# Low-weight passes of the dynamic convolution paired through a second shifted feature image, with the feature-stacking work on the Vector, Scalar and GpSimd engines rearranged to feed it

A Trainium2 kernel in raw Bass, reviewed for correctness before it was run.

## The reference

~~~python
import numpy as np
import jax
import jax.numpy as jnp
def _softmax(x, axis=-1):
    return jax.nn.softmax(x, axis=axis)
def _gelu(x):
    return jax.nn.gelu(x, approximate=True)
def _silu(x):
    return jax.nn.silu(x)
def _sigmoid(x):
    return jax.nn.sigmoid(x)
def _layernorm(x, axis=-1, eps=1e-05):
    m = jnp.mean(x, axis=axis, keepdims=True)
    v = jnp.var(x, axis=axis, keepdims=True)
    return (x - m) / jnp.sqrt(v + eps)
def _scatter_add(tgt, idx, src, axis=0):
    return tgt.at[idx].add(src)
def _segment_sum(src, seg, n):
    return jax.ops.segment_sum(src, seg, n)
kernel_name = 'mk_conv_preact_d1_conv_nchw512_r2_c320a2'
def setup_inputs(seed: int=0):
    np.random.seed(seed)
    _w = jnp.asarray
    def _rec_inputs():
        import jax
        import jax.numpy as jnp
        _gk = jax.random.key(seed)
        x = -9.26e-05 + 0.9999 * jax.random.normal(jax.random.fold_in(_gk, 1), (32, 256, 48, 48), jnp.float32)
        return x
    x = _rec_inputs()
    def _L0_conv_setup():
        import jax, jax.numpy as jnp
        import numpy as np
        K = 3
        M = 4
        key = jax.random.key(seed)
        ks = jax.random.split(key, 10)
        N, C, H, W = (32, 256, 48, 48)
        Cm = C // M
        P = 256
        sc = 0.05
        x = jax.random.normal(ks[0], (N, C, H, W), jnp.float32)
        Wc = jax.random.normal(ks[1], (Cm, C), jnp.float32) * sc
        bc = jax.random.normal(ks[2], (Cm,), jnp.float32) * sc
        Wkk = jax.random.normal(ks[3], (K * K,), jnp.float32) * sc
        bkk = jax.random.normal(ks[4], (K * K,), jnp.float32) * sc
        Wck = jax.random.normal(ks[5], (Cm, 2), jnp.float32) * sc
        bck = jax.random.normal(ks[6], (Cm,), jnp.float32) * sc
        b_ad = jax.random.normal(ks[7], (Cm,), jnp.float32) * sc
        Wf = jax.random.normal(ks[8], (P, Cm), jnp.float32) * sc
        bf = jax.random.normal(ks[9], (P,), jnp.float32) * sc
        return {'x': x, 'Wc': Wc, 'bc': bc, 'Wkk': Wkk, 'bkk': bkk, 'Wck': Wck, 'bck': bck, 'b_ad': b_ad, 'Wf': Wf, 'bf': bf}
    _L0_conv_all = _L0_conv_setup()
    _L0_conv_in = {k: v for k, v in _L0_conv_all.items() if k in ('Wc', 'bc', 'Wkk', 'bkk', 'Wck', 'bck', 'b_ad', 'Wf', 'bf')}
    del _L0_conv_all
    return {'x': x, 'L0_conv_Wc': _L0_conv_in['Wc'], 'L0_conv_bc': _L0_conv_in['bc'], 'L0_conv_Wkk': _L0_conv_in['Wkk'], 'L0_conv_bkk': _L0_conv_in['bkk'], 'L0_conv_Wck': _L0_conv_in['Wck'], 'L0_conv_bck': _L0_conv_in['bck'], 'L0_conv_b_ad': _L0_conv_in['b_ad'], 'L0_conv_Wf': _L0_conv_in['Wf'], 'L0_conv_bf': _L0_conv_in['bf']}
def reference(x, L0_conv_Wc, L0_conv_bc, L0_conv_Wkk, L0_conv_bkk, L0_conv_Wck, L0_conv_bck, L0_conv_b_ad, L0_conv_Wf, L0_conv_bf):
    import jax
    import jax.numpy as jnp
    def _L0_conv_ref(x, Wc, bc, Wkk, bkk, Wck, bck, b_ad, Wf, bf):
        import jax, jax.numpy as jnp
        import numpy as np
        K = 3
        M = 4
        N, C, H, W = x.shape
        Cm = Wc.shape[0]
        k = K
        pad = (k - 1) // 2
        f = jax.nn.relu(jnp.einsum('oc,nchw->nohw', Wc, x) + bc[None, :, None, None])
        gk1 = jax.nn.relu(jnp.mean(x, axis=(2, 3)) @ Wc.T + bc)
        g_kern = (gk1[:, :, None] * Wkk[None, None, :] + bkk[None, None, :]).reshape(N, Cm, k, k)
        xm = x.reshape(N, C, k, H // k, k, W // k).max(axis=(3, 5))
        sk = jax.nn.relu(jnp.einsum('oc,nckl->nokl', Wc, xm) + bc[None, :, None, None])
        gs = jnp.stack([g_kern, sk], axis=2)
        dynW = jax.nn.relu(jnp.einsum('oj,ncjkl->nockl', Wck, gs) + bck[None, :, None, None, None])
        def conv_one(fn, wn):
            return jax.lax.conv_general_dilated(fn[None], wn, window_strides=(1, 1), padding=[(pad, pad), (pad, pad)])[0]
        y = jax.vmap(conv_one)(f, dynW) + b_ad[None, :, None, None]
        out = jnp.einsum('oc,nchw->nohw', Wf, y) + bf[None, :, None, None]
        return out
    def _gn(v, G=32, eps=1e-05):
        B_, C_, H_, W_ = v.shape
        g = v.reshape(B_, G, C_ // G, H_, W_)
        m = jnp.mean(g, axis=(2, 3, 4), keepdims=True)
        s = jnp.var(g, axis=(2, 3, 4), keepdims=True)
        return ((g - m) / jnp.sqrt(s + eps)).reshape(v.shape)
    def _ln_c(v, eps=1e-06):
        m = jnp.mean(v, axis=1, keepdims=True)
        s = jnp.var(v, axis=1, keepdims=True)
        return (v - m) / jnp.sqrt(s + eps)
    def _ln_t(v, eps=1e-05):
        m = jnp.mean(v, axis=-1, keepdims=True)
        s = jnp.var(v, axis=-1, keepdims=True)
        return (v - m) / jnp.sqrt(s + eps)
    def _to_tokens(v):
        B_, C_, H_, W_ = v.shape
        return v.reshape(B_, C_, H_ * W_).transpose(0, 2, 1)
    def _from_tokens(t, like):
        B_, C_, H_, W_ = like.shape
        return t.transpose(0, 2, 1).reshape(B_, C_, H_, W_)
    x = x + _L0_conv_ref(_gn(x), L0_conv_Wc, L0_conv_bc, L0_conv_Wkk, L0_conv_bkk, L0_conv_Wck, L0_conv_bck, L0_conv_b_ad, L0_conv_Wf, L0_conv_bf)
    return x
_drawn_inputs = setup_inputs
def setup_inputs(seed=0):
    import zlib
    import numpy as np
    out = dict(_drawn_inputs(seed))
    spreads = {}
    factors = {'L0_conv_bc': 4.168,
     'L0_conv_Wkk': 64.0,
     'L0_conv_bkk': 8.0,
     'L0_conv_b_ad': 8.0,
     'L0_conv_bf': 4.329}
    for name, (base, spread) in spreads.items():
        noise = np.random.default_rng([zlib.crc32(name.encode()), seed]).standard_normal(out[name].shape)
        drawn = base * np.exp(spread * noise) if base else spread * noise
        out[name] = jnp.asarray(drawn.astype(out[name].dtype))
    for name, factor in factors.items():
        out[name] = (out[name] * factor).astype(out[name].dtype)
    return out
~~~

## The kernel before

This version passed the check below.

~~~python
from contextlib import ExitStack
import numpy as np
import concourse.bass as bass
import concourse.mybir as mybir
from concourse.alu_op_type import AluOpType as ALU
ACT = mybir.ActivationFunctionType
F32 = mybir.dt.float32
F32R = mybir.dt.float32r
F16 = mybir.dt.float16
I32 = mybir.dt.int32
AX = mybir.AxisListType
P = 128
HALVES = 2
SIDE = 48
PIX = SIDE * SIDE
C = P * HALVES
CM = 64
K = 3
TAPS = K * K
BLOCK = SIDE // K
GROUP = 8
EPS = 1e-5
HROWS = SIDE // 2
HPIX = HROWS * SIDE
CHUNKS = 3
CROWS = HROWS // CHUNKS
CPIX = CROWS * SIDE
LEFT = 2
PITCH = LEFT + SIDE + 2
RING = 4
UNITS = 3
UPIX = PIX // UNITS
SLOTS = 3
MEAN, NEG = TAPS, TAPS + 1
FEATS = TAPS + 2
XN_BOUND = 136.0
F16_SAFE = 30000.0
EXPONENT_BITS = 0x7F800000
BANK = 512
CONV_BANKS = (0, 1)
UNIT_BANKS = (2, 4)
F_BANKS = (2, 3, 6)
STATS_BANK = 7
def wait(eng, sem, images, add=0, per=1):
    value = images * per + add
    if not isinstance(value, int) or value > 0:
        eng.wait_ge(sem, value)
def build(nc, x, wc_nat, wc_t, wf_t, bc, b_ad, bf, wkk, bkk, wck, bck, group_avg, out):
    N = x.shape[0]
    assert N % RING == 0 and N >= 3 * RING
    ctx = ExitStack()
    with ctx:
        def sb(name, shape, dt=F32):
            return ctx.enter_context(nc.sbuf_tensor(name, shape, dt))
        def sem(name):
            return ctx.enter_context(nc.semaphore(name))
        wcn = sb("wcn", [P, C])
        wct = sb("wct", [P, HALVES, P])
        wft = sb("wft", [P, HALVES, P])
        wf_hi = sb("wf_hi", [P, HALVES, P], F32R)
        wf_lo = sb("wf_lo", [P, HALVES, P], F32R)
        bcs = sb("bcs", [P, 1])
        bads = sb("bads", [P, 1])
        bfs = sb("bfs", [P, HALVES])
        out_bias = sb("out_bias", [P, HALVES])
        kk = sb("kk", [P, 2, TAPS])
        ck = sb("ck", [P, 3, CM])
        gavg = sb("gavg", [P, P])
        bnd = sb("bnd", [P, 16])
        X = sb("X", [P, RING, HALVES, PIX])
        RES = sb("RES", [P, 2, HALVES, PIX])
        unused = sb("unused", [P, 2, HALVES, PIX], mybir.dt.bfloat16)
        feats = sb("feats", [P, 2, HALVES, FEATS])
        proj_in = sb("proj_in", [P, 2, HALVES, FEATS])
        neg_mean = sb("neg_mean", [P, 2])
        sq = sb("sq", [P, 2])
        norm = sb("norm", [P, 2, 5])
        wcn_t = sb("wcn_t", [P, 2, HALVES, P])
        pool_g = sb("pool_g", [P, 2, TAPS])
        mean_act = sb("mean_act", [P, 2, TAPS + 1])
        f_bias = sb("f_bias", [P, 2])
        dyn_a = sb("dyn_a", [P, TAPS, CM])
        dyn_b = sb("dyn_b", [P, TAPS, CM])
        dyn_hi = sb("dyn_hi", [P, 2, TAPS, CM], F16)
        dyn_lo = sb("dyn_lo", [P, 2, TAPS, CM], F16)
        f32 = sb("f32", [P, 2, HROWS, SIDE])
        f_lo = sb("f_lo", [P, 2, HROWS, SIDE], F16)
        S = sb("S", [P, 2, SIDE + 2, PITCH], F16)
        Y = sb("Y", [P, 2, 2, HPIX], F32R)
        Yf = Y[:].bitcast(F32)
        ps = ctx.enter_context(nc.psum_tensor("ps", [P, 8, BANK], F32))
        pst = ps[:, STATS_BANK, :]
        const_in = sem("const_in")
        setup_dve = sem("setup_dve")
        pads_zero = sem("pads_zero")
        bound_all = sem("bound_all")
        bias_mm = sem("bias_mm")
        weights_ready = sem("weights_ready")
        loaded = [[sem(f"loaded_{b}_{t}") for t in range(HALVES)] for b in range(RING)]
        stored = [[sem(f"stored_{b}_{t}") for t in range(HALVES)] for b in range(2)]
        means = sem("means")
        maxima = sem("maxima")
        gmean_mm = sem("gmean_mm")
        neg_ready = sem("neg_ready")
        squares = sem("squares")
        gvar_mm = sem("gvar_mm")
        var_ready = sem("var_ready")
        std_ready = sem("std_ready")
        norm_step = sem("norm_step")
        wcn_ready = sem("wcn_ready")
        proj_mm = sem("proj_mm")
        relu_ready = sem("relu_ready")
        fbias_ready = sem("fbias_ready")
        gains_ready = sem("gains_ready")
        dyn_step = sem("dyn_step")
        dyn_ready = sem("dyn_ready")
        f_mm = sem("f_mm")
        f_evac = sem("f_evac")
        flo_ready = sem("flo_ready")
        f_moved = sem("f_moved")
        f_stacked = sem("f_stacked")
        conv_mm = sem("conv_mm")
        y_hi = sem("y_hi")
        y_lo = sem("y_lo")
        out_mm = sem("out_mm")
        result = sem("result")
        xd = x.rearrange("n (p t) f -> n p t f", t=HALVES)
        od = out.rearrange("n (p t) f -> n p t f", t=HALVES)
        DYN_STEPS, NORM_STEPS, OUT_UNITS = 5, 2, HALVES * UNITS
        CONSTS = 15
        def over_images(eng, step):
            for i in range(-2, RING):
                step(i, i % RING)
            with eng.Fori(1, N // RING - 1) as body:
                for u in range(RING):
                    step(body * RING + u, u)
            for i in range(N - RING, N + 1):
                step(i, i % RING)
        def inside(i):
            return not isinstance(i, int) or 0 <= i < N
        def wait_loaded(eng, i, u, t):
            b = (u + 2) % RING
            if isinstance(i, int):
                eng.wait_ge(loaded[b][t], 16 * ((i + 2) // RING + 1))
            else:
                eng.wait_ge(loaded[b][t], i * 4 + (4 * (2 - b) + 16))
        block = ctx.enter_context(nc.Block())
        @block.sync
        def _(sp):
            for lo in (0, CM):
                sp.dma_start(wcn[lo:lo + CM, :], wc_nat).then_inc(const_in, 16)
                sp.dma_start(wct[:, :, lo:lo + CM], wc_t).then_inc(const_in, 16)
                sp.dma_start(wft[lo:lo + CM, :, :], wf_t).then_inc(const_in, 16)
                sp.dma_start(bcs[lo:lo + CM, :], bc).then_inc(const_in, 16)
                sp.dma_start(bads[lo:lo + CM, :], b_ad).then_inc(const_in, 16)
            sp.dma_start(kk[:, 0, :], wkk).then_inc(const_in, 16)
            sp.dma_start(kk[:, 1, :], bkk).then_inc(const_in, 16)
            sp.dma_start(ck[:, 0:2, :], wck).then_inc(const_in, 16)
            sp.dma_start(ck[:, 2, :], bck).then_inc(const_in, 16)
            sp.dma_start(bfs[:], bf).then_inc(const_in, 16)
            for t in range(HALVES):
                sp.dma_start(X[:, 0, t, :], xd[0, :, t, :]).then_inc(loaded[0][t], 16)
            def step(i, u):
                prev, new = i - 1, i + 3
                for t in range(HALVES):
                    if inside(prev):
                        wait(sp, result, prev, UNITS * (t + 1), OUT_UNITS)
                    if inside(new):
                        sp.dma_start(X[:, (u - 1) % RING, t, :], xd[new, :, t, :]) \
                            .then_inc(loaded[(u - 1) % RING][t], 16)
                    if inside(prev):
                        sp.dma_start(od[prev, :, t, :], RES[:, (u - 1) % 2, t, :]) \
                            .then_inc(stored[(u - 1) % 2][t], 16)
            over_images(sp, step)
            for b in range(2):
                for t in range(HALVES):
                    sp.wait_ge(stored[b][t], 16 * (N // 2))
        @block.gpsimd
        def _(pool):
            nc.gpsimd.memset(feats[:], 0.0).then_inc(pads_zero, 1)
            nc.gpsimd.memset(S[:], 0.0).then_inc(pads_zero, 1)
            pool.wait_ge(setup_dve, 3)
            nc.gpsimd.partition_all_reduce(bnd[:, 2:3], bnd[:, 1:2], P, bass.bass_isa.ReduceOp.max) \
                .then_inc(bound_all, 1)
            pool.wait_ge(weights_ready, 1)
            def step(i, u):
                j, par = i + 1, (u + 1) % 2
                if not inside(j):
                    return
                wait(pool, gains_ready, j, 1)
                wait(pool, dyn_ready, j, 0, 2)
                w0 = ck[:, 0:1, :].to_broadcast([P, TAPS, CM])
                w1 = ck[:, 1:2, :].to_broadcast([P, TAPS, CM])
                b0 = ck[:, 2:3, :].to_broadcast([P, TAPS, CM])
                g = pool_g[:, par, :].unsqueeze(2).to_broadcast([P, TAPS, CM])
                s = mean_act[:, par, 0:TAPS].unsqueeze(2).to_broadcast([P, TAPS, CM])
                nc.gpsimd.tensor_tensor(dyn_a[:], w0, g, ALU.mult).then_inc(dyn_step, 1)
                nc.gpsimd.tensor_tensor(dyn_b[:], w1, s, ALU.mult).then_inc(dyn_step, 1)
                wait(pool, dyn_step, j, 2, DYN_STEPS)
                nc.gpsimd.tensor_tensor(dyn_a[:], dyn_a[:], dyn_b[:], ALU.add).then_inc(dyn_step, 1)
                wait(pool, dyn_step, j, 3, DYN_STEPS)
                nc.gpsimd.tensor_tensor(dyn_a[:], dyn_a[:], b0, ALU.add).then_inc(dyn_step, 1)
                wait(pool, dyn_step, j, 4, DYN_STEPS)
                wait(pool, f_evac, j, CHUNKS, CHUNKS)
                nc.gpsimd.tensor_tensor(f_lo[:, par], f32[:, par],
                                        S[:, par, 1:1 + HROWS, LEFT:LEFT + SIDE], ALU.subtract) \
                    .then_inc(flo_ready, 1)
                nc.gpsimd.tensor_scalar(dyn_b[:], dyn_a[:], 0.0, None, ALU.max).then_inc(dyn_step, 1)
                nc.gpsimd.tensor_scalar(dyn_hi[:, par], dyn_a[:], 0.0, None, ALU.max).then_inc(dyn_ready, 1)
                wait(pool, dyn_step, j, 5, DYN_STEPS)
                wait(pool, dyn_ready, j, 1, 2)
                nc.gpsimd.tensor_tensor(dyn_lo[:, par], dyn_b[:], dyn_hi[:, par], ALU.subtract) \
                    .then_inc(dyn_ready, 1)
            over_images(pool, step)
        @block.scalar
        def _(act):
            act.dma_start(gavg[:], group_avg).then_inc(const_in, 16)
            act.wait_ge(pads_zero, 2)
            def step(i, u):
                j, par = i + 1, (u + 1) % 2
                if inside(j):
                    wait(act, fbias_ready, j, 1)
                    for c in range(CHUNKS):
                        rows = slice(CROWS * c, CROWS * (c + 1))
                        src = ps[:, F_BANKS[c], 0:CPIX].rearrange("p (r w) -> p r w", w=SIDE)
                        wait(act, f_mm, j, c + 1, CHUNKS)
                        nc.scalar.activation(S[:, par, 1 + CROWS * c:1 + CROWS * (c + 1), LEFT:LEFT + SIDE],
                                             src, ACT.Relu, bias=f_bias[:, par:par + 1])
                        nc.scalar.activation(f32[:, par, rows, :], src, ACT.Relu,
                                             bias=f_bias[:, par:par + 1]).then_inc(f_evac, 1)
                s, sb_, spar = i + 2, (u + 2) % RING, u % 2
                if inside(s):
                    for t in range(HALVES):
                        wait_loaded(act, i, u, t)
                        nc.scalar.activation(unused[:, 0, t], X[:, sb_, t, :], ACT.Identity,
                                             scale=1.0 / PIX, accum_out=feats[:, spar, t, MEAN:MEAN + 1]) \
                            .then_inc(means, 1)
                def y_high(c):
                    wait(act, conv_mm, i, c + 1, CHUNKS)
                    for h in range(2):
                        lanes = slice(CM * h, CM * (h + 1))
                        nc.scalar.activation(Y[lanes, u % 2, h, CPIX * c:CPIX * (c + 1)],
                                             ps[lanes, CONV_BANKS[(CHUNKS * u + c) % 2], 0:CPIX],
                                             ACT.Copy).then_inc(y_hi, 1)
                if inside(i):
                    y_high(0)
                if inside(s):
                    wait(act, neg_ready, s, 1)
                    nc.scalar.activation(unused[:, 1].rearrange("p t f -> p (t f)"), X[:, sb_].rearrange("p t f -> p (t f)"), ACT.Square,
                                         bias=neg_mean[:, spar:spar + 1],
                                         accum_out=sq[:, spar:spar + 1]).then_inc(squares, 1)
                if inside(i):
                    y_high(1)
                if inside(s):
                    wait(act, var_ready, s, 1)
                    nc.scalar.activation(norm[:, spar, 1:2], norm[:, spar, 0:1], ACT.Sqrt) \
                        .then_inc(std_ready, 1)
                if inside(i):
                    y_high(2)
            over_images(act, step)
        @block.vector
        def _(dve):
            done = [0]
            def link(ins):
                done[0] += 1
                ins.then_inc(setup_dve, 1)
                dve.wait_ge(setup_dve, done[0])
            def pow2_below(col):
                c = bnd[:, col:col + 1].bitcast(I32)
                link(nc.vector.tensor_scalar(c, c, EXPONENT_BITS, None, ALU.bitwise_and))
            dve.wait_ge(const_in, 16 * (CONSTS + 1))
            dve.wait_ge(pads_zero, 2)
            link(nc.vector.tensor_reduce(bnd[:, 0:1], wcn[:], AX.X, ALU.add, apply_absolute_value=True))
            link(nc.vector.tensor_reduce(bnd[:, 15:16], bcs[:], AX.X, ALU.add, apply_absolute_value=True))
            link(nc.vector.scalar_tensor_tensor(out=bnd[:, 1:2], in0=bnd[:, 0:1], scalar=XN_BOUND,
                                                in1=bnd[:, 15:16], op0=ALU.mult, op1=ALU.add))
            dve.wait_ge(bound_all, 1)
            link(nc.vector.tensor_scalar(bnd[:, 3:4], bnd[:, 2:3], 1e-20, 1.0 / F16_SAFE, ALU.max, ALU.mult))
            link(nc.vector.reciprocal(bnd[:, 4:5], bnd[:, 3:4]))
            pow2_below(4)
            link(nc.vector.reciprocal(bnd[:, 5:6], bnd[:, 4:5]))
            link(nc.vector.tensor_reduce(bnd[:, 6:8], kk[:], AX.X, ALU.max, apply_absolute_value=True))
            link(nc.vector.tensor_reduce(bnd[:, 8:11], ck[:], AX.X, ALU.max, apply_absolute_value=True))
            link(nc.vector.scalar_tensor_tensor(out=bnd[:, 11:12], in0=bnd[:, 2:3], scalar=bnd[:, 6:7],
                                                in1=bnd[:, 7:8], op0=ALU.mult, op1=ALU.add))
            link(nc.vector.scalar_tensor_tensor(out=bnd[:, 11:12], in0=bnd[:, 11:12], scalar=bnd[:, 8:9],
                                                in1=bnd[:, 10:11], op0=ALU.mult, op1=ALU.add))
            link(nc.vector.scalar_tensor_tensor(out=bnd[:, 11:12], in0=bnd[:, 2:3], scalar=bnd[:, 9:10],
                                                in1=bnd[:, 11:12], op0=ALU.mult, op1=ALU.add))
            link(nc.vector.tensor_scalar(bnd[:, 11:12], bnd[:, 11:12], 1e-20, 1.0 / F16_SAFE, ALU.max, ALU.mult))
            link(nc.vector.reciprocal(bnd[:, 12:13], bnd[:, 11:12]))
            pow2_below(12)
            link(nc.vector.reciprocal(bnd[:, 13:14], bnd[:, 12:13]))
            dve.wait_ge(bias_mm, 1)
            link(nc.vector.tensor_tensor(out_bias[:], pst[:, 0:HALVES], bfs[:], ALU.add))
            link(nc.vector.tensor_scalar(wft[:], wft[:], bnd[:, 5:6], bnd[:, 13:14], ALU.mult, ALU.mult))
            link(nc.vector.tensor_copy(wf_hi[:], wft[:]))
            link(nc.vector.tensor_tensor(wf_lo[:], wft[:], wf_hi[:].bitcast(F32), ALU.subtract))
            link(nc.vector.tensor_scalar(wct[:], wct[:], bnd[:, 4:5], None, ALU.mult))
            link(nc.vector.tensor_scalar(bcs[:], bcs[:], bnd[:, 4:5], None, ALU.mult))
            link(nc.vector.tensor_scalar(kk[:, 0, :], kk[:, 0, :], bnd[:, 5:6], None, ALU.mult))
            link(nc.vector.tensor_scalar(ck[:], ck[:], bnd[:, 12:13], None, ALU.mult))
            link(nc.vector.tensor_scalar(ck[:, 1, :], ck[:, 1, :], bnd[:, 5:6], None, ALU.mult))
            nc.vector.memset(bnd[:, 14:15], 1.0).then_inc(weights_ready, 1)
            def y_low(i, u, c):
                for h in range(2):
                    src, dst = slice(CM * h, CM * (h + 1)), slice(CM * (1 - h), CM * (2 - h))
                    wait(dve, y_hi, i, 2 * c + h + 1, 2 * CHUNKS)
                    ins = nc.vector.tensor_tensor(Y[dst, u % 2, h, CPIX * c:CPIX * (c + 1)],
                                                  ps[src, CONV_BANKS[(CHUNKS * u + c) % 2], 0:CPIX],
                                                  Yf[src, u % 2, h, CPIX * c:CPIX * (c + 1)], ALU.subtract)
                ins.then_inc(y_lo, 1)
            def unit(j, u, k):
                t, part = divmod(k, UNITS)
                bank = UNIT_BANKS[k % 2]
                span = slice(UPIX * part, UPIX * (part + 1))
                if part == 0 and not (isinstance(j, int) and j < 2):
                    if isinstance(j, int):
                        dve.wait_ge(stored[u % 2][t], 16 * (j // 2))
                    else:
                        dve.wait_ge(stored[u % 2][t], j * 8 - 8 * (u % 2))
                wait(dve, out_mm, j, k + 1, OUT_UNITS)
                nc.vector.scalar_tensor_tensor(
                    out=RES[:, u % 2, t, span].rearrange("p (b f) -> p b f", b=2),
                    in0=ps[:, bank:bank + 2, 0:UPIX // 2], scalar=out_bias[:, t:t + 1],
                    in1=X[:, u, t, span].rearrange("p (b f) -> p b f", b=2),
                    op0=ALU.add, op1=ALU.add).then_inc(result, 1)
            def step(i, u):
                j, par, s, spar, sb_ = i + 1, (u + 1) % 2, i + 2, u % 2, (u + 2) % RING
                prev, pu = i - 1, (u - 1) % RING
                if inside(prev):
                    y_low(prev, pu, 2)
                if inside(s):
                    for t in range(HALVES):
                        wait_loaded(dve, i, u, t)
                        blocks = X[:, sb_, t, :].rearrange("p (k h l w) -> p k l h w", k=K, h=BLOCK, l=K)
                        nc.vector.tensor_reduce(
                            feats[:, spar, t, 0:TAPS].rearrange("p (k l) -> p k l", k=K),
                            blocks, AX.XY, ALU.max).then_inc(maxima, 1)
                if inside(prev):
                    unit(prev, pu, 0)
                if inside(j):
                    top, bottom = slice(1, 1 + HROWS), slice(1 + HROWS, 1 + SIDE)
                    cols = slice(LEFT, LEFT + SIDE)
                    wait(dve, flo_ready, j, 1)
                    nc.vector.tensor_copy(S[0:CM, par, bottom, cols], S[CM:P, par, top, cols]) \
                        .then_inc(f_moved, 1)
                    nc.vector.tensor_copy(S[CM:P, par, bottom, cols], f_lo[CM:P, par])
                    wait(dve, f_moved, j, 1)
                    nc.vector.tensor_copy(S[CM:P, par, top, cols], f_lo[0:CM, par]).then_inc(f_stacked, 1)
                if inside(s):
                    wait(dve, gmean_mm, s, 1)
                    nc.vector.tensor_scalar(neg_mean[:, spar:spar + 1], pst[:, 0:1], -1.0, None, ALU.mult) \
                        .then_inc(neg_ready, 1)
                if inside(prev):
                    unit(prev, pu, 1)
                if inside(i):
                    y_low(i, u, 0)
                if inside(prev):
                    unit(prev, pu, 2)
                if inside(prev):
                    unit(prev, pu, 3)
                if inside(i):
                    y_low(i, u, 1)
                if inside(prev):
                    unit(prev, pu, 4)
                    unit(prev, pu, 5)
                if inside(s):
                    var, std, r0, e, half = (norm[:, spar, q:q + 1] for q in range(5))
                    wait(dve, gvar_mm, s, 1)
                    nc.vector.tensor_scalar(var, pst[:, 1:2], 1.0 / PIX, EPS, ALU.mult, ALU.add) \
                        .then_inc(var_ready, 1)
                    wait(dve, neg_ready, s, 1)
                    wait(dve, maxima, s, HALVES, HALVES)
                    wait(dve, means, s, HALVES, HALVES)
                    nc.vector.tensor_scalar(proj_in[:, spar], feats[:, spar], neg_mean[:, spar:spar + 1],
                                            None, ALU.add)
                    wait(dve, std_ready, s, 1)
                    nc.vector.reciprocal(r0, std).then_inc(norm_step, 1)
                    wait(dve, norm_step, s, 1, NORM_STEPS + 1)
                    nc.vector.scalar_tensor_tensor(out=e, in0=r0, scalar=var, in1=r0,
                                                   op0=ALU.mult, op1=ALU.mult).then_inc(norm_step, 1)
                    wait(dve, norm_step, s, 2, NORM_STEPS + 1)
                    nc.vector.tensor_scalar(half, e, -0.5, 1.5, ALU.mult, ALU.add).then_inc(norm_step, 1)
                    wait(dve, norm_step, s, 3, NORM_STEPS + 1)
                    nc.vector.tensor_scalar(wcn_t[:, spar], wct[:], r0, half, ALU.mult, ALU.mult) \
                        .then_inc(wcn_ready, 1)
                if inside(s):
                    wait(dve, proj_mm, s, 1)
                    nc.vector.tensor_scalar(mean_act[:, spar], pst[:, 4:4 + TAPS + 1], bcs[:], 0.0,
                                            ALU.add, ALU.max).then_inc(relu_ready, 1)
                    nc.vector.tensor_scalar(f_bias[:, spar:spar + 1], pst[:, 4 + NEG:5 + NEG], bcs[:], None,
                                            ALU.add).then_inc(fbias_ready, 1)
                    wait(dve, relu_ready, s, 1)
                    nc.vector.scalar_tensor_tensor(out=pool_g[:, spar, :], in0=kk[:, 0, :],
                                                   scalar=mean_act[:, spar, MEAN:MEAN + 1],
                                                   in1=kk[:, 1, :], op0=ALU.mult, op1=ALU.add) \
                        .then_inc(gains_ready, 1)
            over_images(dve, step)
        @block.tensor
        def _(pe):
            pe.wait_ge(const_in, 16 * (CONSTS + 1))
            for t in range(HALVES):
                mm = nc.tensor.matmul(pst[:, t:t + 1], wft[0:CM, t, :], bads[0:CM, :], start=True, stop=True)
            mm.then_inc(bias_mm, 1)
            pe.wait_ge(weights_ready, 1)
            def step(i, u):
                j, s, spar = i + 1, i + 2, u % 2
                prev, pu = i - 1, (u - 1) % RING
                if inside(j):
                    wait(pe, wcn_ready, j, 1)
                    for c in range(CHUNKS):
                        if c < 2:
                            if inside(i - 2):
                                wait(pe, result, i - 2, 5, OUT_UNITS)
                        else:
                            wait(pe, f_evac, i, CHUNKS, CHUNKS)
                        for t in range(HALVES):
                            for h in range(2):
                                at = HPIX * h + CPIX * c
                                mm = nc.tensor.matmul(ps[CM * h:CM * (h + 1), F_BANKS[c], 0:CPIX],
                                                      wcn_t[:, (u + 1) % 2, t, 0:CM],
                                                      X[:, (u + 1) % RING, t, at:at + CPIX],
                                                      start=(t == 0), stop=(t == HALVES - 1))
                        mm.then_inc(f_mm, 1)
                def unit(k):
                    if not inside(prev):
                        return
                    t, part = divmod(k, UNITS)
                    if k == 0:
                        wait(pe, y_lo, prev, CHUNKS, CHUNKS)
                        if inside(j):
                            wait(pe, f_evac, j, 2, CHUNKS)
                    wait(pe, result, prev, k - 1, OUT_UNITS)
                    for q in range(2):
                        at = UPIX * part + CPIX * q
                        src = Y[:, pu % 2, at // HPIX, at % HPIX:at % HPIX + CPIX]
                        for w in (wf_hi, wf_lo):
                            mm = nc.tensor.matmul(ps[:, UNIT_BANKS[k % 2] + q, 0:CPIX], w[:, t, :], src,
                                                  start=(w is wf_hi), stop=(w is wf_lo))
                    mm.then_inc(out_mm, 1)
                def conv(slot):
                    if not inside(i):
                        return
                    c, part = divmod(slot, SLOTS)
                    if part == 0:
                        if c == 0:
                            wait(pe, f_stacked, i, 1)
                            wait(pe, dyn_ready, i, 2, 2)
                        wait(pe, y_lo, i, c - 1, CHUNKS)
                    passes = [(w, tap) for w in (dyn_hi, dyn_lo) for tap in range(TAPS)]
                    some = len(passes) // SLOTS
                    for n in range(some * part, some * (part + 1)):
                        w, tap = passes[n]
                        dy, dx = divmod(tap, K)
                        for h in range(2):
                            r = HROWS * h + CROWS * c + dy
                            mm = nc.tensor.matmul(
                                ps[CM * h:CM * (h + 1), CONV_BANKS[(CHUNKS * u + c) % 2], 0:CPIX],
                                w[:, u % 2, tap, :],
                                S[:, u % 2, r:r + CROWS, LEFT - 1 + dx:LEFT - 1 + dx + SIDE],
                                start=(n == 0), stop=(n == len(passes) - 1))
                    if part == SLOTS - 1:
                        mm.then_inc(conv_mm, 1)
                def group_mean():
                    if inside(s):
                        wait(pe, means, s, HALVES, HALVES)
                        wait(pe, gains_ready, j, 1)
                        for t in range(HALVES):
                            mm = nc.tensor.matmul(pst[:, 0:1], gavg[:], feats[:, spar, t, MEAN:MEAN + 1],
                                                  start=(t == 0), stop=(t == HALVES - 1))
                        mm.then_inc(gmean_mm, 1)
                def group_var():
                    if inside(s):
                        wait(pe, squares, s, 1)
                        nc.tensor.matmul(pst[:, 1:2], gavg[:], sq[:, spar:spar + 1], start=True, stop=True) \
                            .then_inc(gvar_mm, 1)
                def project():
                    if inside(s):
                        wait(pe, wcn_ready, s, 1)
                        for t in range(HALVES):
                            mm = nc.tensor.matmul(pst[:, 4:4 + FEATS], wcn_t[:, spar, t, :],
                                                  proj_in[:, spar, t, :],
                                                  start=(t == 0), stop=(t == HALVES - 1))
                        mm.then_inc(proj_mm, 1)
                conv(0)
                conv(1)
                unit(0)
                conv(2)
                unit(1)
                group_mean()
                conv(3)
                unit(2)
                conv(4)
                unit(3)
                conv(5)
                unit(4)
                conv(6)
                unit(5)
                group_var()
                conv(7)
                conv(8)
                project()
            over_images(pe, step)
def kernel(x, L0_conv_Wc, L0_conv_bc, L0_conv_Wkk, L0_conv_bkk, L0_conv_Wck, L0_conv_bck,
           L0_conv_b_ad, L0_conv_Wf, L0_conv_bf):
    import concourse.bacc as bacc
    from concourse.bass_utils import run_bass_kernel_spmd
    x = np.asarray(x)
    n = x.shape[0]
    rows = lambda a, *shape: np.ascontiguousarray(np.broadcast_to(np.asarray(a), (P, *shape)))
    arrays = {
        "x": x.reshape(n, C, PIX),
        "wc_nat": np.asarray(L0_conv_Wc),
        "wc_t": np.ascontiguousarray(np.asarray(L0_conv_Wc).T).reshape(P, HALVES, CM),
        "wf_t": np.ascontiguousarray(np.asarray(L0_conv_Wf).reshape(P, HALVES, CM).transpose(2, 1, 0)),
        "bc": np.asarray(L0_conv_bc).reshape(CM, 1),
        "b_ad": np.asarray(L0_conv_b_ad).reshape(CM, 1),
        "bf": np.asarray(L0_conv_bf).reshape(P, HALVES),
        "wkk": rows(L0_conv_Wkk, TAPS),
        "bkk": rows(L0_conv_bkk, TAPS),
        "wck": rows(np.asarray(L0_conv_Wck).T, 2, CM),
        "bck": rows(L0_conv_bck, CM),
        "group_avg": np.kron(np.eye(P * HALVES // GROUP), np.full((GROUP // HALVES,) * 2, 1.0 / GROUP))
        .astype(np.float32),
    }
    nc = bacc.Bacc("TRN2", target_bir_lowering=False, num_devices=1)
    args = [nc.dram_tensor(k, a.shape, mybir.dt.from_np(a.dtype), kind="ExternalInput").ap()
            for k, a in arrays.items()]
    out = nc.dram_tensor("out", (n, C, PIX), F32, kind="ExternalOutput").ap()
    build(nc, *args, out)
    r = run_bass_kernel_spmd(nc, [arrays], core_ids=[0])
    return r.results[0]["out"].reshape(x.shape)
~~~

## The change

The convolution splits both weights and features into float16 high and low parts, and used 18 matmul passes per chunk. The low-weight passes only need the high features, so this version puts tap row 0 on the lower 64 partitions and tap row 1 on the upper 64 of a new image `Q`, whose upper half is shifted by one row. Three passes over `Q` and three over `S` then replace nine, giving 15 passes per chunk. The Vector engine moves the row-1 low weights into place and fills the lower half of `Q`, and the Scalar engine fills the upper half.

~~~diff
--- before.py
+++ after.py
@@ -85,8 +85,9 @@
         dyn_lo = sb("dyn_lo", [P, 2, TAPS, CM], F16)
         f32 = sb("f32", [P, 2, HROWS, SIDE])
         f_lo = sb("f_lo", [P, 2, HROWS, SIDE], F16)
         S = sb("S", [P, 2, SIDE + 2, PITCH], F16)
+        Q = sb("Q", [P, 2, SIDE, PITCH], F16)
         Y = sb("Y", [P, 2, 2, HPIX], F32R)
         Yf = Y[:].bitcast(F32)
         ps = ctx.enter_context(nc.psum_tensor("ps", [P, 8, BANK], F32))
         pst = ps[:, STATS_BANK, :]
@@ -113,13 +114,15 @@
         fbias_ready = sem("fbias_ready")
         gains_ready = sem("gains_ready")
         dyn_step = sem("dyn_step")
         dyn_ready = sem("dyn_ready")
+        dyn_paired = sem("dyn_paired")
         f_mm = sem("f_mm")
         f_evac = sem("f_evac")
         flo_ready = sem("flo_ready")
         f_moved = sem("f_moved")
         f_stacked = sem("f_stacked")
+        q_upper = sem("q_upper")
         conv_mm = sem("conv_mm")
         y_hi = sem("y_hi")
         y_lo = sem("y_lo")
         out_mm = sem("out_mm")
@@ -178,8 +181,9 @@
         @block.gpsimd
         def _(pool):
             nc.gpsimd.memset(feats[:], 0.0).then_inc(pads_zero, 1)
             nc.gpsimd.memset(S[:], 0.0).then_inc(pads_zero, 1)
+            nc.gpsimd.memset(Q[:], 0.0).then_inc(pads_zero, 1)
             pool.wait_ge(setup_dve, 3)
             nc.gpsimd.partition_all_reduce(bnd[:, 2:3], bnd[:, 1:2], P, bass.bass_isa.ReduceOp.max) \
                 .then_inc(bound_all, 1)
             pool.wait_ge(weights_ready, 1)
@@ -214,9 +218,9 @@
             over_images(pool, step)
         @block.scalar
         def _(act):
             act.dma_start(gavg[:], group_avg).then_inc(const_in, 16)
-            act.wait_ge(pads_zero, 2)
+            act.wait_ge(pads_zero, 3)
             def step(i, u):
                 j, par = i + 1, (u + 1) % 2
                 if inside(j):
                     wait(act, fbias_ready, j, 1)
@@ -234,8 +238,13 @@
                         wait_loaded(act, i, u, t)
                         nc.scalar.activation(unused[:, 0, t], X[:, sb_, t, :], ACT.Identity,
                                              scale=1.0 / PIX, accum_out=feats[:, spar, t, MEAN:MEAN + 1]) \
                             .then_inc(means, 1)
+                if inside(j):
+                    wait(act, f_moved, j, 1)
+                    nc.scalar.activation(Q[CM:P, par, :, LEFT:LEFT + SIDE],
+                                         S[0:CM, par, 1:1 + SIDE, LEFT:LEFT + SIDE], ACT.Copy) \
+                        .then_inc(q_upper, 1)
                 def y_high(c):
                     wait(act, conv_mm, i, c + 1, CHUNKS)
                     for h in range(2):
                         lanes = slice(CM * h, CM * (h + 1))
@@ -268,9 +277,9 @@
             def pow2_below(col):
                 c = bnd[:, col:col + 1].bitcast(I32)
                 link(nc.vector.tensor_scalar(c, c, EXPONENT_BITS, None, ALU.bitwise_and))
             dve.wait_ge(const_in, 16 * (CONSTS + 1))
-            dve.wait_ge(pads_zero, 2)
+            dve.wait_ge(pads_zero, 3)
             link(nc.vector.tensor_reduce(bnd[:, 0:1], wcn[:], AX.X, ALU.add, apply_absolute_value=True))
             link(nc.vector.tensor_reduce(bnd[:, 15:16], bcs[:], AX.X, ALU.add, apply_absolute_value=True))
             link(nc.vector.scalar_tensor_tensor(out=bnd[:, 1:2], in0=bnd[:, 0:1], scalar=XN_BOUND,
                                                 in1=bnd[:, 15:16], op0=ALU.mult, op1=ALU.add))
@@ -329,25 +338,32 @@
                 j, par, s, spar, sb_ = i + 1, (u + 1) % 2, i + 2, u % 2, (u + 2) % RING
                 prev, pu = i - 1, (u - 1) % RING
                 if inside(prev):
                     y_low(prev, pu, 2)
+                if inside(i):
+                    wait(dve, dyn_ready, i, 2, 2)
+                    nc.vector.tensor_copy(dyn_lo[CM:P, u % 2, 0:K], dyn_lo[CM:P, u % 2, K:2 * K]) \
+                        .then_inc(dyn_paired, 1)
                 if inside(s):
                     for t in range(HALVES):
                         wait_loaded(dve, i, u, t)
                         blocks = X[:, sb_, t, :].rearrange("p (k h l w) -> p k l h w", k=K, h=BLOCK, l=K)
                         nc.vector.tensor_reduce(
                             feats[:, spar, t, 0:TAPS].rearrange("p (k l) -> p k l", k=K),
                             blocks, AX.XY, ALU.max).then_inc(maxima, 1)
+                top, bottom = slice(1, 1 + HROWS), slice(1 + HROWS, 1 + SIDE)
+                cols = slice(LEFT, LEFT + SIDE)
+                if inside(j):
+                    wait(dve, f_evac, j, CHUNKS, CHUNKS)
+                    nc.vector.tensor_copy(S[0:CM, par, bottom, cols], S[CM:P, par, top, cols]) \
+                        .then_inc(f_moved, 1)
+                    wait(dve, f_moved, j, 1)
+                    nc.vector.tensor_copy(Q[0:CM, par, 1:SIDE, :], S[0:CM, par, 1:SIDE, :])
                 if inside(prev):
                     unit(prev, pu, 0)
                 if inside(j):
-                    top, bottom = slice(1, 1 + HROWS), slice(1 + HROWS, 1 + SIDE)
-                    cols = slice(LEFT, LEFT + SIDE)
                     wait(dve, flo_ready, j, 1)
-                    nc.vector.tensor_copy(S[0:CM, par, bottom, cols], S[CM:P, par, top, cols]) \
-                        .then_inc(f_moved, 1)
                     nc.vector.tensor_copy(S[CM:P, par, bottom, cols], f_lo[CM:P, par])
-                    wait(dve, f_moved, j, 1)
                     nc.vector.tensor_copy(S[CM:P, par, top, cols], f_lo[0:CM, par]).then_inc(f_stacked, 1)
                 if inside(s):
                     wait(dve, gmean_mm, s, 1)
                     nc.vector.tensor_scalar(neg_mean[:, spar:spar + 1], pst[:, 0:1], -1.0, None, ALU.mult) \
@@ -445,21 +461,22 @@
                     c, part = divmod(slot, SLOTS)
                     if part == 0:
                         if c == 0:
                             wait(pe, f_stacked, i, 1)
-                            wait(pe, dyn_ready, i, 2, 2)
+                            wait(pe, q_upper, i, 1)
+                            wait(pe, dyn_paired, i, 1)
                         wait(pe, y_lo, i, c - 1, CHUNKS)
-                    passes = [(w, tap) for w in (dyn_hi, dyn_lo) for tap in range(TAPS)]
+                    passes = [(dyn_hi[:, u % 2, tap, :], S, *divmod(tap, K)) for tap in range(TAPS)]
+                    passes += [(dyn_lo[:, u % 2, dx, :], Q, 0, dx) for dx in range(K)]
+                    passes += [(dyn_lo[:, u % 2, 2 * K + dx, :], S, 2, dx) for dx in range(K)]
                     some = len(passes) // SLOTS
                     for n in range(some * part, some * (part + 1)):
-                        w, tap = passes[n]
-                        dy, dx = divmod(tap, K)
+                        w, src, dy, dx = passes[n]
                         for h in range(2):
                             r = HROWS * h + CROWS * c + dy
                             mm = nc.tensor.matmul(
                                 ps[CM * h:CM * (h + 1), CONV_BANKS[(CHUNKS * u + c) % 2], 0:CPIX],
-                                w[:, u % 2, tap, :],
-                                S[:, u % 2, r:r + CROWS, LEFT - 1 + dx:LEFT - 1 + dx + SIDE],
+                                w, src[:, u % 2, r:r + CROWS, LEFT - 1 + dx:LEFT - 1 + dx + SIDE],
                                 start=(n == 0), stop=(n == len(passes) - 1))
                     if part == SLOTS - 1:
                         mm.then_inc(conv_mm, 1)
                 def group_mean():
~~~

## The check

The check is the build for the chip, then a run in the instruction-level simulator with its race detector on. The run must end, and the outputs must be finite and agree with the reference within bounds. The ways it can end:

A. it passes
B. a data race: two accesses to the same memory (SBUF, PSUM or DRAM) that nothing orders, a PSUM bank conflict among them
C. a semaphore race: a wait that different increments can meet, or an increment or clear that is not ordered with a wait and can change what the wait sees
D. deadlock or hang: instructions wait on each other for ever, whether the build finds the cycle, the simulator stops, or the run times out
E. NaN or inf turns up in an output or on the way
F. wrong values: finite, but they differ from the reference by more than the check allows
G. a read of memory that was never written or still holds another tile's data, or an access out of bounds
H. the build refuses the kernel: no space, an operand or instruction that the hardware rules do not allow, or a check of the builder such as low-precision accumulation
I. the chip stops the program with an error

## The review, before the run

**Q contents and indices.** `Q[0:CM, par, r]` holds `S` row r: rows 1..47 are copied and row 0 stays zero from the memset. `Q[CM:P, par, r]` holds `S` row r+1, from `S[0:CM, par, 1:1 + SIDE, ...]`.
- With dy = 0, r is at most 24 + 16 = 40, so rows 40..47 fit in 48. Columns reach 51 of 52.
- Pad columns are zero below (copied from `S`) and above (memset, never overwritten).
- The third tap row reads `S` at r up to 42, rows 42..49 of 50.

**Weights.** `dyn_lo[CM:P, u % 2, 0:K]` receives taps 3..5, so a `Q` pass computes tap (0,dx) below and tap (1,dx) above. Taps 6..8 are untouched and duplicated on both halves. There are 9 + 3 + 3 = 15 passes, so `some` = 5 and `start` and `stop` fall on n = 0 and n = 14.

**dyn_lo ordering.**
- Pool writes image i, and DVE waits for `dyn_ready` ≥ 2i+2, which is the `dyn_lo` increment.
- PE waits for `dyn_paired` ≥ i+1, which also carries `dyn_hi`, so dropping PE's own `dyn_ready` wait loses nothing.
- Reuse by image i+2: conv(i) precedes f_mm(i+2) on PE, then `f_evac`, then Pool, which waits for it before writing `dyn_hi` or `dyn_lo`.
- DVE's copy for image i precedes conv(i) through `dyn_paired`.

**S ordering.** The move into `S[0:CM, par, bottom]` now starts at `f_evac` instead of `flo_ready`.
- It can overlap Pool's `f_lo` subtraction, which reads rows 1..24. The move writes rows 25..48 and only reads `S[CM:P]` top, so they do not collide.
- The destructive write of `f_lo[0:CM]` into `S[CM:P]` top still waits for `flo_ready` and comes after the `f_moved` wait.
- PE's old reads, conv(j-2), precede f_mm(j), hence `f_evac` for j.

**Q ordering.**
- ACT writes the upper half after `f_moved`, so both halves of the high features are in place. DVE writes the lower half after its own `f_moved` wait.
- PE waits for `q_upper` and `f_stacked`. The lower copy precedes the `f_stacked` increment on DVE, the same in-order reliance as the old unmarked `f_lo[CM:P]` copy.
- Reuse two images later is behind f_mm(j), like `S`.
- The ACT read of `S[0:CM]` may overlap DVE writes to `S[CM:P]`; the partitions differ.

**Initialisation.** Pool raises `pads_zero` three times, and both ACT and DVE now wait for 3. PE inherits this through them.

**Deadlock.** This deserves the least trust, since DVE gained two early waits and ACT one. In step i:
- DVE needs `dyn_ready` for i, finished by Pool's step i-1 from `f_evac` of i.
- DVE needs `f_evac` for i+1, which ACT issues at the top of step i. That needs f_mm(i+1) at the top of PE's step i, which needs only `wcn_ready` and `result` from DVE's step i-1 and `f_evac` of i.
- ACT then waits for `f_moved`, which DVE issues before `unit(prev, pu, 0)`. It therefore needs nothing from conv(i) or from ACT's later `y_high(0)`.
- PE's conv(0) needs `q_upper` from ACT's step i-1 and `dyn_paired` from early in DVE's step i.

No cycle closes. Prologue and epilogue guards match: `dyn_paired` is produced and consumed for 0..N-1, as are `q_upper` and `f_moved`.

**PSUM.** Convolution chunk g = 3i+c still waits for `y_lo` ≥ g-1, so its bank was drained at g-2. The unit and feature banks keep their waits.

**Space.** `Q` adds 2·48·52·2 = 9,984 bytes per partition. The sum goes from about 190,072 to 200,056 bytes, plus small padding. The Trainium skill's SBUF page gives about 208 KiB (212,992 bytes) usable, so it fits.

**Operand rules.** The ACT copy goes from partitions 0..63 to 64..127 with matching shapes and start partitions that are multiples of 32. DVE already makes such moves. Nothing new takes two SBUF inputs from different quadrants.

**Numerics.** Low-weight times low-feature is dropped for six taps, about 2^-22 relative to the main product. The float16 copies are exact.

Chances: A 89%, B 4%, C 1%, D 2%, E 0.5%, F 1%, G 0.5%, H 1.5%, I 0.5%.

Forecast: A.

## The result

The version passed the check.

## An earlier try

An earlier version of this change failed with a data race:

~~~text
RaceCondition: Serialization hazard (Pool instruction with Q7 core 0 reading SBUF partitions 64-79 then Pool instruction with Q7 core 4 reading SBUF partitions 64-79): the earlier instruction is Pool instruction #19 and engine Pool is only synchronized with Pool instructions through #17 when the current instruction issues; two Q7 cores both reading, or both writing, the same 16 SBUF partitions at the same time can corrupt data and hang the Pool engine (seen on trn2 hardware). Make the Pool engine wait for the earlier instruction's completion before it issues the current one.
Earlier instruction:
I-277 :  PL TensorTensor out=[dt.float16@dyn_pair_set+24576:[[384, 64], [1, 192]]] in=[dt.float32@dyn_b_set+37056:[[576, 64], [1, 192]], dt.float16@dyn_hi_set+73920:[[1152, 64], [1, 192]]] op=AluOpType.subtract 
Current instruction:
I-278 :  PL TensorTensor out=[dt.float16@dyn_lo_set:[[384, 128], [1, 192]]] in=[dt.float32@dyn_b_set+384:[[576, 128], [1, 192]], dt.float16@dyn_hi_set+384:[[1152, 128], [1, 192]]] op=AluOpType.subtract  update:S[dyn_ready]++1
~~~

From that version to this one:

~~~diff
--- before.py
+++ after.py
@@ -82,8 +82,7 @@
         dyn_a = sb("dyn_a", [P, TAPS, CM])
         dyn_b = sb("dyn_b", [P, TAPS, CM])
         dyn_hi = sb("dyn_hi", [P, 2, TAPS, CM], F16)
-        dyn_lo = sb("dyn_lo", [P, 2, K, CM], F16)
-        dyn_pair = sb("dyn_pair", [P, 2, K, CM], F16)
+        dyn_lo = sb("dyn_lo", [P, 2, TAPS, CM], F16)
         f32 = sb("f32", [P, 2, HROWS, SIDE])
         f_lo = sb("f_lo", [P, 2, HROWS, SIDE], F16)
         S = sb("S", [P, 2, SIDE + 2, PITCH], F16)
@@ -116,6 +115,7 @@
         gains_ready = sem("gains_ready")
         dyn_step = sem("dyn_step")
         dyn_ready = sem("dyn_ready")
+        dyn_paired = sem("dyn_paired")
         f_mm = sem("f_mm")
         f_evac = sem("f_evac")
         flo_ready = sem("flo_ready")
@@ -213,12 +213,8 @@
                 nc.gpsimd.tensor_scalar(dyn_hi[:, par], dyn_a[:], 0.0, None, ALU.max).then_inc(dyn_ready, 1)
                 wait(pool, dyn_step, j, 5, DYN_STEPS)
                 wait(pool, dyn_ready, j, 1, 2)
-                for dst, lanes, row in ((dyn_pair, slice(0, CM), 0), (dyn_pair, slice(CM, P), 1),
-                                        (dyn_lo, slice(0, P), 2)):
-                    taps = slice(K * row, K * (row + 1))
-                    ins = nc.gpsimd.tensor_tensor(dst[lanes, par], dyn_b[lanes, taps],
-                                                  dyn_hi[lanes, par, taps], ALU.subtract)
-                ins.then_inc(dyn_ready, 1)
+                nc.gpsimd.tensor_tensor(dyn_lo[:, par], dyn_b[:], dyn_hi[:, par], ALU.subtract) \
+                    .then_inc(dyn_ready, 1)
             over_images(pool, step)
         @block.scalar
         def _(act):
@@ -343,6 +339,10 @@
                 prev, pu = i - 1, (u - 1) % RING
                 if inside(prev):
                     y_low(prev, pu, 2)
+                if inside(i):
+                    wait(dve, dyn_ready, i, 2, 2)
+                    nc.vector.tensor_copy(dyn_lo[CM:P, u % 2, 0:K], dyn_lo[CM:P, u % 2, K:2 * K]) \
+                        .then_inc(dyn_paired, 1)
                 if inside(s):
                     for t in range(HALVES):
                         wait_loaded(dve, i, u, t)
@@ -463,11 +463,11 @@
                         if c == 0:
                             wait(pe, f_stacked, i, 1)
                             wait(pe, q_upper, i, 1)
-                            wait(pe, dyn_ready, i, 2, 2)
+                            wait(pe, dyn_paired, i, 1)
                         wait(pe, y_lo, i, c - 1, CHUNKS)
                     passes = [(dyn_hi[:, u % 2, tap, :], S, *divmod(tap, K)) for tap in range(TAPS)]
-                    passes += [(dyn_pair[:, u % 2, dx, :], Q, 0, dx) for dx in range(K)]
-                    passes += [(dyn_lo[:, u % 2, dx, :], S, 2, dx) for dx in range(K)]
+                    passes += [(dyn_lo[:, u % 2, dx, :], Q, 0, dx) for dx in range(K)]
+                    passes += [(dyn_lo[:, u % 2, 2 * K + dx, :], S, 2, dx) for dx in range(K)]
                     some = len(passes) // SLOTS
                     for n in range(some * part, some * (part + 1)):
                         w, src, dy, dx = passes[n]
~~~

## Which parts matter

Each of these was run through the same check:

- the change without its part at lines 218 to 238 (from `act.wait_ge(pads_zero, 2)`) of the kernel before: deadlocked ("DeadlockException: Deadlock detected! / simulate(): machine quiescent with 20 timeline(s) still parked — deadlock: /   core 0 I-1077: parked on SemWait { wait: SyncWait { sync_type: semaphore, id: 120, ant_name: Some("gmean_mm"), wait_mode: sem_ge_imm, wait_value: Some(3), wait_reg: None }, receive_overhead_ns: 7 }")
- the change without its part at lines 272 to 333 (from `dve.wait_ge(pads_zero, 2)`) of the kernel before: deadlocked ("DeadlockException: Deadlock detected! / simulate(): machine quiescent with 55 timeline(s) still parked — deadlock: /   core 0 I-1099: parked on SemWait { wait: SyncWait { sync_type: semaphore, id: 120, ant_name: Some("gmean_mm"), wait_mode: sem_ge_imm, wait_value: Some(3), wait_reg: None }, receive_overhead_ns: 7 }")
- the change without its part at lines 340 to 349 (from `if inside(prev):`) of the kernel before: passed the check

## Why

**Low weights.** The earlier try had Pool produce them with three subtractions over different partition ranges. The tool stopped it: "two Q7 cores both reading, or both writing, the same 16 SBUF partitions at the same time". Pool #19 covered 64 partitions starting at partition 64, and core 0 read partitions 64-79. The next instruction covered 128 partitions, and core 4 read the same partitions with no wait between.

This version keeps one 128-partition instruction, `nc.gpsimd.tensor_tensor(dyn_lo[:, par], dyn_b[:], dyn_hi[:, par], ALU.subtract)`. DVE moves row 1 afterwards, following `wait(dve, dyn_ready, i, 2, 2)`, and raises `dyn_paired`. PE waits for that, and through it for `dyn_hi` as well.

Two images later the buffer is protected by `wait(pool, f_evac, j, CHUNKS, CHUNKS)`. That value needs f_mm of the same image, which PE issues after the older image's conv.

**The new handshakes.** Two runs, each with the increment of one new semaphore left out, deadlocked; neither left out a wait of PE.
- Without lines 218 to 238, nothing increments `q_upper`. Without lines 272 to 333, nothing increments `dyn_paired`.
- In PE code order, step i = -2 runs `group_mean()` for s = 0 and step -1 for s = 1, so `gmean_mm` reaches 2.
- In step 0, `conv(0)` comes before `group_mean()` and waits for the missing semaphore to reach 1.
- DVE's `wait(dve, gmean_mm, s, 1)` in its step 0 has s = 2 and needs 3, which is the printed wait value. DVE is the visible waiter; PE at `conv(0)` is the holder.

**Early feature move.** DVE now moves the high features after `wait(dve, f_evac, j, CHUNKS, CHUNKS)`, while Pool may still be subtracting. Pool reads S rows 1 to 24 and the move writes rows 25 to 48. The overwrite of `S[CM:P, par, top, cols]` stays behind `wait(dve, flo_ready, j, 1)`. Moving that overwrite up as well would let it race with Pool's read (not run).

ACT waits for `f_moved` before `y_high(0)`. On DVE the increment depends on features already evacuated, on work of earlier images, and on the load of image i+2, which SP issues after the `result` increments of image i-2, so no cycle forms.

**Q contents.** The lower half holds S row r and the upper half holds row r+1. One Q pass therefore adds tap (0,dx) and tap (1,dx). There are 9+3+3 = 15 passes, and 15 // 3 = 5 per slot, so `start` and `stop` still meet n = 0 and n = 14.

**What the evidence does not settle.** The version without lines 340 to 349 passed. The inserted block sits directly before line 340. Read that way, the run had the old later move and no copy into `Q[0:CM]`, so that half stayed at its memset zeros and the row-0 low-weight products were missing.

That run shows two things. Placing the move early is not needed to avoid deadlock. The bounds also did not notice a correction of roughly 2^-11 of the weight on three taps. So the pass by itself does not prove the lower half of Q; the indices do.

The rise of `pads_zero` from 2 to 3 was reverted only together with a handshake that deadlocked, one engine at a time. An early wait against the Q memset was therefore never tested alone (not run).

## On a chip

No chip run is shown. The lower Q copy carries no increment of its own and reaches PE only through later increments of the same queue, `f_stacked` and then `dyn_paired` among them, which is how the code reads. The Trainium skill's VectorE page reports stale same-engine reads on trn2 between consecutive Vector ops with no semaphore; whether an unmarked earlier write is always visible to PE here is supported by nothing shown beyond the simulator pass.

## The review in hindsight

The forecast was right. The deciding step was the deadlock trace: it placed `f_evac`, `f_moved`, `q_upper` and `dyn_paired` in each engine's code order and found that none depends on a later wait. The two deadlocked runs fit a PE that hangs at `conv(0)` when the increment of either new semaphore is missing.

The argument that `f_moved` is safe because "DVE issues before `unit(prev, pu, 0)`" is sufficient but stronger than needed. With the move back behind that unit the kernel also passed, since what PE runs up to and including `unit(0)` needs nothing from ACT's current step but `f_evac`, which ACT raises before it waits for `f_moved`.

One real gap is in the numerics. The review judged the dropped low-by-low terms at about 2^-22. It did not say that the whole low-weight set is only about 2^-11 of the weights, so that an error in Q could pass unseen. The run without lines 340 to 349 suggests that this happens.

## What to carry to other kernels

When work on partition halves is split over several Pool instructions, check which Q7 core touches which partitions in each. The earlier try failed on two unsynchronised reads of the same 16 partitions, and one full-width Pool instruction followed by a Vector copy removed the fault. For every new semaphore, find its increment and place it in code order against the first wait, because the wait named in a deadlock message may only be queued behind the real holder. When a change touches a small correction term, check its indices by hand, since a pass within bounds may not show that the term is present.
